# A change to a kernel

A Trainium2 kernel in Tile for eight cores. Each change is traced through the code before it is run; then its result is given, and at the end why.

## The inputs

From the reference program:

~~~python
kernel_name = 'mk_macaron_d1_jaxref_r8_36e828'
~~~

The reference program's inputs, by name, type and shape, before any split over the cores:

~~~text
L0_attn_x: bfloat16 [4, 1024, 128]
L0_attn_W_qkv: bfloat16 [128, 128]
L0_attn_W_o: bfloat16 [128, 128]
L0_ffn_ln_g: bfloat16 [128]
L0_ffn_ln_b: bfloat16 [128]
L0_ffn_router_w: bfloat16 [128, 8]
L0_ffn_eg: bfloat16 [8, 128]
L0_ffn_eb: bfloat16 [8, 128]
L0_ffn_W1: bfloat16 [8, 128, 512]
L0_ffn_b1: bfloat16 [8, 512]
L0_ffn_W2: bfloat16 [8, 128, 512]
L0_ffn_b2: bfloat16 [8, 512]
L0_ffn_Wo: bfloat16 [8, 512, 128]
L0_ffn_bo: bfloat16 [8, 128]
~~~

## The kernel

This version passes the check below.

~~~python
import concourse.bass as bass
import concourse.tile as tile
from concourse import mybir
from concourse.dve_ops import TENSOR_ADD_SAT, TENSOR_MUL_SAT
from concourse.libnrt import (
    PhysicalAddress,
    get_dma_mask_from_physical,
    logical_to_physical_core_id,
)
from concourse.kernels.custom_comms.operand import DstId, remote_transfer
A = mybir.ActivationFunctionType
OP = mybir.AluOpType
F32 = mybir.dt.float32
F32R = mybir.dt.float32r
BF = mybir.dt.bfloat16
F16 = mybir.dt.float16
EPS = 1e-5
NE = 8
G8 = [list(range(8))]
ISQ = 1.0 / 8.0**0.5
def input_shard_spec():
    return {
        "L0_attn_x": (("core_a", "core_b"), "hbm", None),
        "L0_attn_W_qkv": ("hbm", None),
    }
def send(tc, cc, sem, target, src, slot, neng, only=None):
    for arm in tc.SwitchCoreId([mybir.EngineType.Pool], n=512):
        rank = arm.logical % 8
        tgt = target(rank)
        if tgt is None:
            continue
        dst = logical_to_physical_core_id(arm.logical - rank + tgt, arm.node_id_4, trn_type="TRN2")
        pa = PhysicalAddress.from_phys(dst)
        mask = get_dma_mask_from_physical(arm.pa.phys, dst)
        engines = [e for e in range(16) if mask >> e & 1]
        engines = engines[(rank * neng) % len(engines):][:neng] if neng < len(engines) else engines
        cc.remote_dma_fused(
            [
                remote_transfer(
                    dst_ids=[DstId(rid=pa.rid, pnc=pa.pnc)],
                    dma_engine_mask=sum(1 << e for e in engines),
                    remote_sem=sem.sem,
                    src=src,
                    dst=slot(rank),
                )
            ]
        )
def kernel(tc, ins, outs):
    nc = tc.nc
    x_in, w_qkv, w_o = ins["L0_attn_x"], ins["L0_attn_W_qkv"], ins["L0_attn_W_o"]
    g_in, b_in, r_in = ins["L0_ffn_ln_g"], ins["L0_ffn_ln_b"], ins["L0_ffn_router_w"]
    eg_in, eb_in = ins["L0_ffn_eg"], ins["L0_ffn_eb"]
    w1_in, b1_in, w2_in, b2_in = ins["L0_ffn_W1"], ins["L0_ffn_b1"], ins["L0_ffn_W2"], ins["L0_ffn_b2"]
    wo_in, bo_in = ins["L0_ffn_Wo"], ins["L0_ffn_bo"]
    out = outs[0]
    with tc.sbuf_pool(name="const", bufs=1) as cp:
        def ct(shape, dt, name):
            return cp.tile(shape, dt, name=name)
        xb = ct([128, 4, 128], BF, "xb")
        nc.sync.dma_start(out=xb[:], in_=x_in[0].rearrange("(p c) d -> p c d", c=4))
        gb = ct([128, 2, 128], BF, "gb")
        nc.scalar.dma_start(out=gb[:, 0, :], in_=g_in[:].partition_broadcast(128))
        nc.scalar.dma_start(out=gb[:, 1, :], in_=b_in[:].partition_broadcast(128))
        stage = ct([88, 128], BF, "stage")
        nc.sync.dma_start(out=stage[64:72, :], in_=eg_in[:, :])
        nc.sync.dma_start(out=stage[72:80, :], in_=eb_in[:, :])
        nc.scalar.dma_start(out=stage[32:64, :], in_=b2_in.rearrange("e (c h) -> (e c) h", h=128))
        nc.sync.dma_start(out=stage[0:32, :], in_=b1_in.rearrange("e (c h) -> (e c) h", h=128))
        rt = ct([128, NE], BF, "rt")
        nc.scalar.dma_start(out=rt[:], in_=r_in[:, :])
        nc.sync.dma_start(out=stage[80:88, :], in_=bo_in[:, :])
        b1row = ct([128, NE * 4, 128], BF, "b1row")
        nc.vector.memset(b1row[:], 0.0)
        nc.scalar.dma_start(out=b1row[0:1], in_=b1_in.rearrange("(o e) (c h) -> o (e c) h", o=1, h=128))
        mhalf = ct([128, 4], F32, "mhalf")
        nc.vector.memset(mhalf[:], -0.5)
        warm = ct([128, 1], F32, "warm")
        nc.vector.memset(warm[:], 0.0)
        nc.scalar.activation(warm[:], warm[:], A.Silu)
        ident = ct([128, 128], F32, "ident")
        nc.vector.memset(ident[:], 0.0)
        nc.gpsimd.affine_select(out=ident[:], in_=ident[:], compare_op=OP.not_equal, fill=1.0, base=0, pattern=[[-1, 128]], channel_multiplier=1)
        identb = ct([128, 128], BF, "identb")
        nc.vector.tensor_copy(identb[:], ident[:])
        identh = ct([128, 128], F16, "identh")
        nc.vector.tensor_copy(identh[:], ident[:])
        identr = ct([128, 128], F32R, "identr")
        nc.vector.tensor_copy(identr[:], ident[:])
        ones = ct([128, 512], BF, "ones")
        nc.vector.memset(ones[:], 1.0)
        lim = ct([128, 2], F32, "lim")
        nc.vector.memset(lim[:, 0:1], 1e4)
        nc.vector.memset(lim[:, 1:2], -1e4)
        hmask = ct([128, 2], F32, "hmask")
        nc.vector.memset(hmask[:], 0.0)
        for k in range(4):
            nc.vector.memset(hmask[32 * k : 32 * k + 32, k % 2 : k % 2 + 1], 1.0)
        neg20 = ct([128, 1], F32, "neg20")
        nc.vector.memset(neg20[:], -20.0)
        gbf = ct([128, 2, 128], F32, "gbf")
        nc.vector.tensor_copy(gbf[:], gb[:])
        rtf = ct([128, NE], F32, "rtf")
        nc.vector.tensor_copy(rtf[:], rt[:])
        x0 = ct([128, 4, 128], F32, "x0")
        nc.vector.tensor_copy(x0[:], xb[:])
        b2c = ct([128, 32], F32, "b2c")
        b2r = ct([128, 32], F32, "b2r")
        ege = ct([128, 24], F32, "ege")
        gdram = {t: nc.dram_tensor("gates" + t, [NE, 4, 128], F32) for t in "12"}
        with tc.psum_pool(name="ps0", bufs=1) as pp:
            st = pp.tile([128, 88], BF, name="st")
            nc.tensor.transpose(st[:], stage[:], identb[0:88, 0:88])
            nc.vector.tensor_copy(ege[:], st[:, 64:88])
            nc.vector.tensor_copy(b2r[:], st[:, 32:64])
            nc.vector.tensor_scalar(b2c[:], st[:, 32:64], 20.0, None, op0=OP.add)
        def stats(wp, src, tag):
            mv = wp.tile([128, 4, 2], F32, name="mv" + tag)
            for c in range(4):
                bs = wp.tile([128, 6], F32, name=f"bs{c}")
                nc.vector.bn_stats(bs[:], src[:, c, :])
                nc.vector.bn_aggr(mv[:, c, :], bs[:])
            return mv
        def rstd(wp, mv, s1, s2, tag):
            v = wp.tile([128, 4], F32, name="v" + tag)
            nc.vector.tensor_scalar(v[:], mv[:, :, 1], s1, s2, op0=OP.mult, op1=OP.add)
            r = wp.tile([128, 4], F32, name="r" + tag)
            nc.gpsimd.tensor_tensor(r[:], v[:], mhalf[:], op=OP.pow)
            return r
        def normalize(dst, src, mv, r):
            for c in range(4):
                nc.vector.tensor_scalar(dst[:, c, :], src[:, c, :], mv[:, c, 0:1], r[:, c : c + 1], op0=OP.subtract, op1=OP.mult)
        def load_weights(lo, hi):
            for e in range(lo, hi):
                nc.gpsimd.dma_start(out=w2[:, e, :], in_=w2_in[e])
                nc.gpsimd.dma_start(out=w1[:, e, :], in_=w1_in[e])
                nc.gpsimd.dma_start(out=wo[:, e], in_=wo_in[e].rearrange("(c h) d -> h c d", h=128))
        def ffn(xsrc, acc, tag):
            with tc.sbuf_pool(name="f" + tag, bufs=1) as wp, tc.sbuf_pool(name="fw" + tag, bufs=3) as hp, tc.sbuf_pool(name="fy" + tag, bufs=4) as yp_:
                xeT = [wp.tile([128, 512], F32R, name=f"xe{e}") for e in range(NE)]
                G = wp.tile([128, NE, 512], F32, name="G")
                accT = wp.tile([128, 512], F32, name="accT")
                if tag == "1":
                    load_weights(0, 1)
                with tc.psum_pool(name="pr" + tag, bufs=1) as pp:
                    mv = stats(wp, xsrc, "a")
                    r = rstd(wp, mv, 1.0 + EPS, EPS * EPS, "a")
                    xf = wp.tile([128, 4, 128], F32, name="xf")
                    xc = wp.tile([128, 4, 128], F32, name="xc")
                    for c in range(4):
                        nc.vector.scalar_tensor_tensor(xc[:, c, :], xsrc[:, c, :], mv[:, c, 0:1], gbf[:, 0, :], op0=OP.subtract, op1=OP.mult)
                    for c in range(4):
                        nc.vector.scalar_tensor_tensor(xf[:, c, :], xc[:, c, :], r[:, c : c + 1], gbf[:, 1, :], op0=OP.mult, op1=OP.add)
                    mv2 = stats(wp, xf, "b")
                    r2 = rstd(wp, mv2, 1.0, EPS, "b")
                    if tag == "1":
                        load_weights(1, NE)
                    z = wp.tile([128, 4, 128], F32, name="z")
                    normalize(z, xf, mv2, r2)
                    zps = pp.tile([128, 512], F32, name="zps")
                    xps = pp.tile([128, 512], F32, name="xps")
                    for c in range(4):
                        nc.tensor.transpose(xps[:, c * 128 : c * 128 + 128], xf[:, c, :], ident[:])
                    for c in range(4):
                        nc.tensor.transpose(zps[:, c * 128 : c * 128 + 128], z[:, c, :], ident[:])
                    nc.vector.tensor_scalar(xeT[0][:], zps[:], ege[:, 0:1], ege[:, 8:9], op0=OP.mult, op1=OP.add)
                    xT = wp.tile([128, 4, 128], F32, name="xT")
                    nc.scalar.copy(xT[:], xps[:].rearrange("p (c t) -> p c t", c=4))
                    zT = wp.tile([128, 512], F32, name="zT")
                    nc.scalar.copy(zT[:], zps[:])
                    for e in range(1, NE):
                        nc.gpsimd.tensor_scalar(xeT[e][:], zT[:], ege[:, e : e + 1], ege[:, 8 + e : 9 + e], op0=OP.mult, op1=OP.add)
                    lps = pp.tile([128, 4, NE], F32, name="lps")
                    for c in range(4):
                        nc.tensor.matmul(lps[:, c, :], xT[:, c, :], rtf[:], start=True, stop=True)
                    lg = wp.tile([128, 4, NE], F32, name="lg")
                    nc.vector.tensor_copy(lg[:], lps[:])
                    top = wp.tile([128, 4, 8], F32, name="top")
                    for c in range(4):
                        nc.vector.max(top[:, c, :], lg[:, c, :])
                    d = wp.tile([128, 4], F32, name="d")
                    nc.vector.tensor_tensor(d[:], top[:, :, 0], top[:, :, 1], op=OP.subtract)
                    t = wp.tile([128, 4, 1], F32, name="t")
                    nc.scalar.activation(t[:, :, 0], d[:], A.Tanh, scale=0.5)
                    g2 = wp.tile([128, 4, 1], F32, name="g2")
                    nc.vector.tensor_scalar(g2[:], t[:], -0.25, 0.25, op0=OP.mult, op1=OP.add)
                    t2 = wp.tile([128, 4, 1], F32, name="t2")
                    nc.vector.tensor_scalar(t2[:], t[:], 0.5, None, op0=OP.mult)
                    a1 = wp.tile([128, 4, NE], F32, name="a1")
                    nc.vector.tensor_tensor(a1[:], lg[:], top[:, :, 1:2].to_broadcast([128, 4, NE]), op=OP.is_ge)
                    nc.vector.tensor_tensor(a1[:], a1[:], g2[:].to_broadcast([128, 4, NE]), op=OP.mult)
                    gate = wp.tile([128, NE, 4], F32, name="gate")
                    gv = gate[:].rearrange("p e c -> p c e")
                    nc.vector.tensor_tensor(gv, lg[:], top[:, :, 0:1].to_broadcast([128, 4, NE]), op=OP.is_ge)
                    nc.vector.tensor_tensor(gv, gv, t2[:].to_broadcast([128, 4, NE]), op=OP.mult)
                    nc.vector.tensor_tensor(gv, gv, a1[:], op=OP.add)
                    gT = pp.tile([32, 128], F32, name="gT")
                    nc.tensor.transpose(gT[:], gate[:].rearrange("p e c -> p (e c)"), ident[:])
                    gS = wp.tile([32, 128], F32, name="gS")
                    nc.vector.tensor_copy(gS[:], gT[:])
                    nc.sync.dma_start(out=gdram[tag].rearrange("e c p -> (e c) p"), in_=gS[:])
                    for e in range(NE):
                        nc.sync.dma_start(out=G[:, e], in_=gdram[tag][e].rearrange("c p -> (c p)").partition_broadcast(128))
                with tc.psum_pool(name="ph" + tag, bufs=3) as pp, tc.psum_pool(name="py" + tag, bufs=2) as py:
                    for e in range(NE):
                        hs = []
                        for j in range(2):
                            p2 = pp.tile([128, 2, 512], F32, name="ph")
                            p1 = pp.tile([128, 2, 512], F32, name="ph")
                            for k in range(2):
                                c = 2 * j + k
                                nc.tensor.matmul(p2[:, k, :], w2[:, e, c * 128 : c * 128 + 128], xeT[e][:], start=True, stop=True)
                            for k in range(2):
                                c = 2 * j + k
                                nc.tensor.matmul(p1[:, k, :], b1row[:, e * 4 + c, :], ones[:], start=True, stop=False)
                                nc.tensor.matmul(p1[:, k, :], w1[:, e, c * 128 : c * 128 + 128], xeT[e][:], start=False, stop=True)
                            u = hp.tile([128, 2, 512], F32, name="u")
                            s = hp.tile([128, 2, 512], F32, name="s")
                            h = hp.tile([128, 2, 512], F32R, name="h")
                            i = e * 4 + 2 * j
                            if False:
                                nc.vector.custom_op(TENSOR_ADD_SAT, out=u[:], in0=p2[:], in1=b2r[:, i : i + 2].unsqueeze(2).to_broadcast([128, 2, 512]), s0=20.0, s1=-20.0)
                                nc.scalar.activation(s[:], u[:], A.Silu)
                                nc.vector.custom_op(TENSOR_MUL_SAT, out=h[:], in0=s[:], in1=p1[:], s0=1e4, s1=-1e4)
                            else:
                                for k in range(2):
                                    nc.scalar.activation(u[:, k, :], p2[:, k, :], A.Relu, bias=b2c[:, i + k : i + k + 1])
                                nc.scalar.activation(s[:], u[:], A.Silu, bias=neg20[:])
                                v = hp.tile([128, 2, 512], F32, name="v")
                                nc.vector.scalar_tensor_tensor(v[:], s[:], 20.0, p1[:], op0=OP.min, op1=OP.mult)
                                nc.vector.tensor_scalar(h[:], v[:], 1e4, -1e4, op0=OP.min, op1=OP.max)
                            hs.append(h)
                        yp = py.tile([128, 512], F32, name="yp")
                        for c in range(4):
                            nc.tensor.matmul(yp[:], wo[:, e, c, :], hs[c // 2][:, c % 2, :], start=(c == 0), stop=(c == 3))
                        yc = yp_.tile([128, 512], F32, name="yc")
                        nc.vector.custom_op(TENSOR_ADD_SAT, out=yc[:], in0=yp[:], in1=ege[:, 16 + e : 17 + e].to_broadcast([128, 512]), s0=1e4, s1=-1e4)
                        eng = nc.vector if e == NE - 1 else nc.gpsimd
                        dst = accT if e == 0 else yc
                        eng.tensor_tensor(dst[:], yc[:], G[:, e], op=OP.mult)
                        if e:
                            eng.tensor_tensor(accT[:], accT[:], yc[:], op=OP.add)
                    xp = py.tile([128, 4, 128], F32, name="yp")
                    for c in range(4):
                        nc.tensor.transpose(xp[:, c, :], accT[:, c * 128 : c * 128 + 128], ident[:])
                    for c in range(4):
                        nc.vector.tensor_tensor(acc[:, c, :], xp[:, c, :], xsrc[:, c, :], op=OP.add)
        w1 = ct([128, NE, 512], F32R, "w1")
        w2 = ct([128, NE, 512], F32R, "w2")
        wo = ct([128, NE, 4, 128], F32R, "wo")
        every = ct([128, 8, 512], BF, "every")
        x1 = ct([128, 4, 128], F32, "x1")
        ffn(x0, x1, "1")
        wq = ct([64, 128], BF, "wq")
        nc.sync.dma_start(out=wq[:], in_=w_qkv[:, :])
        half = nc.sync.partition_id() % 2
        wot = ct([128, 2, 64], BF, "wot")
        nc.sync.dma_start(out=wot[:, 0, :], in_=w_o[:, bass.ds(half * 64, 64)])
        nc.sync.dma_start(out=wot[:, 1, :], in_=w_o[:, bass.ds(64 - half * 64, 64)])
        nc.gpsimd.memset(every[:], 0.0)
        x2 = ct([128, 4, 128], F32, "x2")
        wqT = ct([128, 64], BF, "wqT")
        wqp = ct([128, 2, 4, 32], BF, "wqp")
        wotT = ct([128, 128], BF, "wotT")
        nc.vector.memset(wqp[:], 0.0)
        with tc.psum_pool(name="psw", bufs=1) as pp:
            t1 = pp.tile([128, 64], BF, name="t1")
            nc.tensor.transpose(t1[:], wq[:], identb[0:64, 0:64])
            nc.vector.tensor_copy(wqT[:], t1[:])
            nc.vector.tensor_copy(wqp[:, :, :, 0:8].rearrange("p g k f -> p (g k) f"), wqT[:].rearrange("p (h f) -> p h f", f=8))
            t2 = pp.tile([128, 128], BF, name="t2")
            nc.tensor.transpose(t2[:], wot[:].rearrange("p a f -> p (a f)"), identb[:])
            nc.vector.tensor_copy(wotT[:], t2[:])
        with tc.sbuf_pool(name="att", bufs=1) as ap, tc.sbuf_pool(name="ep", bufs=1) as ep, tc.sbuf_pool(name="fin", bufs=2) as fp:
            mv = stats(ap, x1, "q")
            r = rstd(ap, mv, 1.0, EPS, "q")
            n1 = ap.tile([128, 4, 128], F16, name="n1")
            normalize(n1, x1, mv, r)
            nc.scalar.activation(warm[:], x1[:, 0, 0:1], A.Exp, scale=0.0)
            nT = ap.tile([128, 512], F16, name="nT")
            nTo = ap.tile([128, 512], F16, name="nTo")
            with tc.psum_pool(name="pn", bufs=1) as pp:
                nps = pp.tile([128, 512], F16, name="nps")
                for c in range(4):
                    nc.tensor.transpose(nps[:, c * 128 : c * 128 + 128], n1[:, c, :], identh[:])
                nc.vector.tensor_copy(nT[:], nps[:])
            with tc.collective(replica_groups=G8, shared_outs=[nTo[:]], sems=1, alternate_barrier_sems=True) as cc:
                send(tc, cc, cc.sems[0], lambda r: r ^ 1, nT[:], lambda r: nTo[:], 16)
                cc.wait_inc(cc.sems[0], 16, acquire=[nTo[:]])
            qT = [[ap.tile([128, 512], F16, name=f"qT{g}{hf}") for hf in range(2)] for g in range(2)]
            qz = [[ap.tile([128, 2, 512], F16, name=f"qz{g}{hf}") for hf in range(2)] for g in range(2)]
            va = [ap.tile([128, 4, 8, 32], F16, name=f"va{hf}") for hf in range(2)]
            at = ap.tile([128, 2, 4, 64], F16, name="at")
            ato = ap.tile([128, 4, 64], F16, name="ato")
            nc.gpsimd.memset(va[0][:], 1.0)
            nc.gpsimd.memset(va[1][:], 1.0)
            with tc.psum_pool(name="pS", bufs=2) as pS, tc.psum_pool(name="pT", bufs=1) as pT, tc.psum_pool(name="pO", bufs=1) as pO:
                def project_q(hf, nt, g):
                    qp = pO.tile([128, 512], F32, name="O0")
                    nc.tensor.matmul(qp[:], wqp[:, g].rearrange("p k f -> p (k f)"), nt[:], start=True, stop=True)
                    nc.vector.tensor_copy(qT[g][hf][:], qp[:])
                    if (hf, g) == (0, 0):
                        nc.scalar.activation(qz[g][hf][:, 0, :], qp[:], A.Copy, scale=hmask[:, 0:1])
                    else:
                        nc.vector.tensor_scalar(qz[g][hf][:, 0, :], qT[g][hf][:], hmask[:, 0:1], None, op0=OP.mult)
                    nc.vector.tensor_scalar(qz[g][hf][:, 1, :], qT[g][hf][:], hmask[:, 1:2], None, op0=OP.mult)
                def project_v(hf, nt):
                    vp = pO.tile([128, 4, 64], F32, name="O1")
                    for c in range(4):
                        nc.tensor.matmul(vp[:, c, :], nt[:, c * 128 : c * 128 + 128], wqT[:], start=True, stop=True)
                    nc.vector.tensor_copy(va[hf][:, :, :, 0:8], vp[:].rearrange("p c (h f) -> p c h f", f=8))
                def unit(g, E, i, lo, hi, kp):
                    hj = lo // 512
                    S = pS.tile([128, 2, 512], F32, name="S")
                    for k in range(2):
                        nc.tensor.matmul(
                            S[:, k, 0 : hi - lo],
                            qz[g][i // 4][64 * k : 64 * k + 64, kp, 128 * (i % 4) : 128 * (i % 4) + 128],
                            qT[g][hj][64 * k : 64 * k + 64, lo - 512 * hj : hi - 512 * hj],
                            start=True,
                            stop=True,
                            tile_position=(64 * k, 0),
                        )
                    nc.scalar.activation(E[i // 2][hj][:, i % 2, kp::2, lo - 512 * hj : hi - 512 * hj], S[:, :, 0 : hi - lo], A.Exp, scale=ISQ)
                def flip(E, i, hj):
                    js = [jj for jj in range(4 * hj, 4 * hj + 4) if jj > i]
                    T = pT.tile([128, 2, 16, 64], BF, name="T")
                    for b in range(4 * len(js)):
                        jj, k = js[b // 4], b % 4
                        for r in range(2):
                            nc.tensor.transpose(
                                T[:, r, b, :],
                                E[i // 2][hj][64 * r : 64 * r + 64, i % 2, k, 128 * (jj % 4) : 128 * (jj % 4) + 128],
                                identb[64 * r : 64 * r + 64, 64 * r : 64 * r + 64],
                                tile_position=(64 * r, 0),
                            )
                    for jp in sorted({jj // 2 for jj in js}):
                        sub = [jj for jj in js if jj // 2 == jp]
                        b0, nb, p0 = 4 * js.index(sub[0]), 4 * len(sub), sub[0] % 2
                        nc.vector.tensor_copy(
                            E[jp][i // 4][:, p0:2, :, 128 * (i % 4) : 128 * (i % 4) + 128].rearrange("p j k (r q) -> p (j k) r q", r=2),
                            T[:, :, b0 : b0 + nb, :].rearrange("p r b q -> p b r q"),
                        )
                def av(g, E, O, i, nh, first, last):
                    for k in range(4):
                        nc.tensor.matmul(
                            O[32 * k : 32 * k + 32, :],
                            va[i // 4][:, i % 4, 4 * g + k, :],
                            E[i // 2][nh][:, i % 2, k, :],
                            start=first,
                            stop=last,
                            tile_position=(0, 32 * k),
                            skip_group_check=True,
                        )
                def finish1(g, O):
                    Os = fp.tile([128, 512], F32, name="Os")
                    nc.vector.tensor_copy(Os[:], O[:])
                    return Os
                def finish2(g, Os, nh):
                    D = pT.tile([128, 8, 4, 32], F32, name="T")
                    for c in range(4):
                        nc.tensor.transpose(D[:, c].rearrange("p k f -> p (k f)"), Os[:, 128 * c : 128 * c + 128], ident[:])
                    rc = fp.tile([128, 4, 4, 1], F32, name="rc")
                    nc.vector.reciprocal(rc[:], D[:, 0:4, :, 8:9])
                    nc.vector.tensor_tensor(
                        at[:, nh, :, 32 * g : 32 * g + 32].rearrange("p c (k f) -> p c k f", f=8),
                        D[:, 0:4, :, 0:8],
                        rc[:].to_broadcast([128, 4, 4, 8]),
                        op=OP.mult,
                    )
                HI = range(4, 8)
                TA = [(i, 128 * i, 512) for i in range(4)]
                TB = [(i, 512, 1024) for i in range(4)]
                TC = [(i, 128 * i, 1024) for i in HI]
                Es, Os_ = {}, {}
                def tiles(g):
                    if g not in Es:
                        Es[g] = [[ep.tile([128, 2, 4, 512], BF, name=f"E{i}_{h}") for h in range(2)] for i in range(4)]
                        Os_[g] = [None, None]
                    return Es[g]
                def do_av(g, i, nh, first, last):
                    if first:
                        Os_[g][nh] = pO.tile([128, 512], F32, name=f"O{nh}")
                    av(g, Es[g], Os_[g][nh], i, nh, first, last)
                    if last:
                        Os_[g][nh] = finish1(g, Os_[g][nh])
                def do_f2(g, nh):
                    finish2(g, Os_[g][nh], nh)
                    if (g, nh) == (1, 1):
                        with tc.collective(replica_groups=G8, shared_outs=[ato[:]], sems=1, alternate_barrier_sems=True) as cc:
                            send(tc, cc, cc.sems[0], lambda r: r ^ 1, at[:, 1].rearrange("p c f -> p (c f)"), lambda r: ato[:].rearrange("p c f -> p (c f)"), 16)
                            cc.wait_inc(cc.sems[0], 16, acquire=[ato[:]])
                order = [(0, s, "A") for s in TA] + [(0, s, "B") for s in TB] + [(0, s, "C") for s in TC]
                order += [(1, s, "B") for s in TB] + [(1, s, "C") for s in TC] + [(1, s, "A") for s in TA]
                left = {(g, nh): 8 for g in range(2) for nh in range(2)}
                avq, f2q = [], []
                def push(n, g, i, nh):
                    k = left[g, nh]
                    left[g, nh] -= 1
                    avq.append((n, g, i, nh, k == 8, k == 1))
                def avstep(n, m):
                    while m and avq and avq[0][0] <= n:
                        _, g, i, nh, first, last = avq.pop(0)
                        do_av(g, i, nh, first, last)
                        if last:
                            f2q.append((n + 1, g, nh))
                        m -= 1
                def f2step(n):
                    while f2q and f2q[0][0] <= n:
                        do_f2(*f2q.pop(0)[1:])
                proj = {0: (project_v, 0, nT), 1: (project_q, 1, nTo, 0), 2: (project_v, 1, nTo), 3: (project_q, 0, nT, 1), 4: (project_q, 1, nTo, 1)}
                with tc.manual_schedule(engines={mybir.EngineType.PE}):
                    project_q(0, nT, 0)
                    flips = []
                    for n, (g, (i, lo, hi), kind) in enumerate(order):
                        E = tiles(g)
                        unit(g, E, i, lo, hi, 0)
                        avstep(n, 2)
                        unit(g, E, i, lo, hi, 1)
                        while flips:
                            flip(*flips.pop(0))
                        if n in proj:
                            proj[n][0](*proj[n][1:])
                        if hi // 128 > i + 1:
                            flips.append((E, i, lo // 512))
                        f2step(n)
                        if len(avq) > 4:
                            avstep(n, 1)
                        push(max(n + 1, 5), g, i, 0 if kind == "A" else 1)
                        if kind == "B" and i == 3:
                            for m in HI:
                                push(n + 2, g, m, 0)
                    n = len(order)
                    for f in flips:
                        flip(*f)
                    avstep(n + 9, 99)
                    f2step(n + 99)
            with tc.psum_pool(name="pz", bufs=1) as pp:
                af = ap.tile([128, 4, 128], F16, name="af")
                nc.vector.tensor_copy(af[:, :, 64:128], ato[:])
                nc.vector.tensor_copy(af[:, :, 0:64], at[:, 0])
                aps = pp.tile([128, 4, 128], F16, name="aps")
                for c in range(4):
                    nc.tensor.transpose(aps[:, c, :], af[:, c, :], identh[:])
                aT = ap.tile([128, 4, 128], F16, name="aT")
                nc.vector.tensor_copy(aT[:], aps[:])
                for c in range(4):
                    op = pp.tile([128, 128], F32, name=f"op{c}")
                    nc.tensor.matmul(op[:], aT[:, c, :], wotT[:], start=True, stop=True)
                    nc.vector.tensor_tensor(x2[:, c, :], op[:], x1[:, c, :], op=OP.add)
                nc.scalar.activation(warm[:], x2[:, 0, 0:1], A.Silu)
        res = ct([128, 4, 128], BF, "res")
        ffn(x2, res, "2")
        with tc.collective(replica_groups=G8, shared_outs=[every[:]], sems=1, alternate_barrier_sems=True) as cc:
            sem = cc.sems[0]
            for arm in tc.SwitchCoreId([mybir.EngineType.Pool], n=512):
                rank = arm.logical % 8
                dst = logical_to_physical_core_id(arm.logical - rank, arm.node_id_4, trn_type="TRN2")
                pa = PhysicalAddress.from_phys(dst)
                mask = get_dma_mask_from_physical(arm.pa.phys, dst)
                engines = [e for e in range(16) if mask >> e & 1][:8]
                cc.remote_dma_fused(
                    [
                        remote_transfer(
                            dst_ids=[DstId(rid=pa.rid, pnc=pa.pnc)],
                            dma_engine_mask=sum(1 << e for e in engines),
                            remote_sem=sem.sem,
                            src=res[:].rearrange("p c d -> p (c d)"),
                            dst=every[:, rank, :],
                        )
                    ]
                )
                if rank == 0:
                    cc.wait_inc(sem, 64, acquire=[every[:]])
        nc.sync.dma_start(out=out.rearrange("b (h p c) d -> p (b h) (c d)", h=2, p=128), in_=every[:])
~~~

## The check

Each version is built for the chip and then run in the instruction-level simulator with its race detector on. The run must end, and the outputs must be finite and agree with the reference within bounds. A version can fail by a data race, a semaphore race, a deadlock, NaN or inf, wrong values, a read of memory that it has not written, or a refusal by the build. The simulator fills memory that was never written with NaN and refuses most reads of bytes that still belong to an earlier tile. Tile gives a tile its slot at its first write; tiles of one tag take their slots in the order in which the code first writes them, while other ready work may be reordered; a deadlock over slots is found when the kernel is built. The race detector takes semaphore waits and drains, with what follows from them, as order. Queue order serves between TensorE's matmuls and transposes, except in the row-tile case below; on another engine it does not order a compute instruction's write after an earlier compute instruction's read, whatever the distance. It also counts as data races, when nothing orders them, two engines on one PSUM bank and 32-partition quadrant, reads included; two matmuls from different row tiles of one tiling mode into one bank and quadrant; and two Pool instructions in which different Q7 cores both read or both write the same 16 partitions, the cores being counted from each operand's start partition. A wait on an engine's compute instruction covers its earlier compute instructions. Most reads of SBUF or PSUM bytes last written under another tensor's name are refused, padding included.

## Change 1, to the kernel above

~~~diff
--- before.py
+++ after.py
@@ -356,14 +356,14 @@
                     nc.vector.tensor_copy(Os[:], O[:])
                     return Os
                 def finish2(g, Os, nh):
-                    D = pT.tile([128, 8, 4, 32], F32, name="T")
+                    D = pO.tile([128, 4, 4, 32], F32, name=f"O{nh}")
                     for c in range(4):
                         nc.tensor.transpose(D[:, c].rearrange("p k f -> p (k f)"), Os[:, 128 * c : 128 * c + 128], ident[:])
                     rc = fp.tile([128, 4, 4, 1], F32, name="rc")
-                    nc.vector.reciprocal(rc[:], D[:, 0:4, :, 8:9])
+                    nc.vector.reciprocal(rc[:], D[:, :, :, 8:9])
                     nc.vector.tensor_tensor(
                         at[:, nh, :, 32 * g : 32 * g + 32].rearrange("p c (k f) -> p c k f", f=8),
-                        D[:, 0:4, :, 0:8],
+                        D[:, :, :, 0:8],
                         rc[:].to_broadcast([128, 4, 4, 8]),
                         op=OP.mult,
                     )
@@ -414,8 +414,8 @@
                     for n, (g, (i, lo, hi), kind) in enumerate(order):
                         E = tiles(g)
                         unit(g, E, i, lo, hi, 0)
+                        unit(g, E, i, lo, hi, 1)
                         avstep(n, 2)
-                        unit(g, E, i, lo, hi, 1)
                         while flips:
                             flip(*flips.pop(0))
                         if n in proj:
@@ -423,8 +423,6 @@
                         if hi // 128 > i + 1:
                             flips.append((E, i, lo // 512))
                         f2step(n)
-                        if len(avq) > 4:
-                            avstep(n, 1)
                         push(max(n + 1, 5), g, i, 0 if kind == "A" else 1)
                         if kind == "B" and i == 3:
                             for m in HI:
~~~

### Trace

1. The diff, hunk by hunk.
 - `finish2`: `D` leaves pool `pT`, tag "T", for pool `pO`, tag `O{nh}`, and shrinks from [128, 8, 4, 32] to [128, 4, 4, 32] F32. The reciprocal and the multiply index it in full.
 - Main loop: the second `unit(g, E, i, lo, hi, 1)` moves ahead of `avstep(n, 2)`.
 - Main loop: `if len(avq) > 4: avstep(n, 1)` is removed.

2. Space and shape of `D`. 4·4·32·4 = 2048 bytes, exactly one bank. `S` takes 4096 bytes, two banks, times bufs=2, so 4 banks. `T` in BF is 2·16·64·2 = 4096 bytes, 2 banks. O0 and O1 take one each. The total is 8 banks, which fits. Each transpose writes `D[:, c]`, 128 columns, and all four c are written, so the `8:9` and `0:8` reads see written bytes. The shapes agree with `rc`.

3. The moved `unit`. Does the second S write before the av work harm anything? The kp=1 call fills `E[...][:, i % 2, 1::2, ...]`, and entries for that i are pushed only at the end of the trip. For g=1 at n=12 it writes tags E0_1; their g=0 readers are the av calls for i=0,1, nh=1, which step 4 places at n=7, and a flip at n=5 and 6. Both lie earlier on PE. The two S tiles use the two slots of `pS`, each freed by its Exp. No cycle follows from this move.

4. With the extra `avstep` gone, at most two av calls run per trip. The queue by hand, written (ready n, g, i, nh):
 - Pushed at n=0..3: (5,0,0..3,0). At n=4..7: (5,0,0,1), (6,0,1,1), (7,0,2,1), (8,0,3,1), then (9,0,4..7,0). At n=8..11: (9,0,4,1), (10,0,5,1), (11,0,6,1), (12,0,7,1). At n=12: (13,1,0,1).
 - Popped at n=5: i=0,1 of (0,0). n=6: i=2,3 of (0,0). n=7: i=0,1 of (0,1). n=8: i=2,3 of (0,1). n=9: i=4,5 of (0,0). n=10: i=6,7 of (0,0), the last, so `f2q` gets (11,0,0). n=11: i=4,5 of (0,1). n=12: i=6,7 of (0,1), the last, so `f2q` gets (13,0,1).
 The flips needed are in time: the one appended at n=10 for i=6 is issued at n=11, before i=7 is used at n=12.

5. Tag O0 around the first `finish2`. At n=11 `f2step(11)` makes D for (0,0) in O0. The O tile of (0,0) was read out by `finish1`, `nc.vector.tensor_copy(Os[:], O[:])`, at n=10. The next O0 tile, (1,0), starts only from entries pushed at n=15 with n+2 = 17. O0 is free for D, and the question closes for this tile.

6. Tag O1 around the second `finish2`. Can a new accumulator take O1 before D does? At n=13 the trip runs unit, unit, `avstep(13, 2)`, then flips, then `f2step(13)`. The head of `avq` is (13,1,0,1), pushed at n=12 with `max(n + 1, 5)` = 13, and `avq[0][0] <= n` holds. Eight entries were left for (1,1), so `first` is true and `Os_[g][nh] = pO.tile(..., name=f"O{nh}")` makes a new O1, written by the av matmuls at once. Its predecessor O1 of (0,1) was released by `finish1` at n=12, so this tile gets the single slot.

7. Later in that trip `f2step(13)` finds (13,0,1) and calls `finish2(0, Os, 1)`, whose `D` is also tag O1 with bufs=1. Its first write is a PE transpose, which needs the slot held by the O1 of (1,1). That slot is released after `finish1(1, ...)`, which follows the last av of (1,1).

8. When is that last av? Continuing: n=14, 15, 16 take i=1,2,3 of (1,1), one each; n=17, 18 take i=4..7 of (1,0); n=19 takes i=4,5 of (1,1); n=20 takes i=6,7, the last. Those matmuls come after D's transposes in PE program order. The block is `tc.manual_schedule(engines={mybir.EngineType.PE})`, so PE keeps the written order. D's transposes wait for a release that depends on PE work behind them: a closed cycle.

9. Can reordering escape it? Tiles of one tag are first written in code order, so D cannot pass the O1 tile of (1,1), and the scheduled PE stream cannot bring the av calls of n=20 ahead of n=13. bufs=1 offers no second slot. In the version before, D used tag "T", whose slot did not depend on open accumulators.

10. Remaining places: D of (1,1) at n=21 follows a finished O1, and (1,0) ends in the tail with `avstep(n + 9, 99)` before `f2step(n + 99)`. Neither adds a fault.

11. Forecast: the slot cycle on O1 at n=13 is independent of timing and is met while the kernel is built, before any data could be wrong. The version should fail as a deadlock over slots.

Verdict before the run: it deadlocks (chance of passing: 3 in 100).

### Result

The version deadlocked.

~~~text
concourse.bass_interp.DeadlockException: Deadlock detected!
Tile O1_1825 (needed by I-1826, InstMatmult from kernel.py::361) is waiting for a slot of tag 'O1' (without tag= or offset=, a tile's tag is its name) of pool 'pO' (bufs=1); all of that tag's slots are held by O1_1785.
If the tiles on a line above must be live at the same time, raise bufs= for their tag or give some of them another tag.
Core 0, ins I-1827, InstMatmult from kernel.py::361 deadlocked waiting for instruction I-1826, InstMatmult from kernel.py::361 to start in instruction I-1827
Core 0, ins I-1828, InstMatmult from kernel.py::361 deadlocked waiting for instruction I-1826, InstMatmult from kernel.py::361 to start in instruction I-1828
Core 0, ins I-1831, InstReciprocal from kernel.py::363 deadlocked waiting for instruction I-1826, InstMatmult from kernel.py::361 to complete in instruction I-1831
Core 0, ins I-1831, InstReciprocal from kernel.py::363 deadlocked waiting for instruction I-1828, InstMatmult from kernel.py::361 to complete in instruction I-1831
Core 0, ins I-1831, InstReciprocal from kernel.py::363 deadlocked waiting for instruction I-1829, InstMatmult 
~~~

## Trying a fix

Steps 6 to 9 found it. O1_1825 is the `D` of (0,1) at n=13, and I-1826 its first transpose. O1_1785, the holder, is the (1,1) accumulator that `avstep(13, 2)` opened. `f2step(n)` must precede `avstep(n, 2)`, so `D` takes and releases O1 first.

~~~diff
--- before.py
+++ after.py
@@ -416,4 +416,5 @@
                         unit(g, E, i, lo, hi, 0)
                         unit(g, E, i, lo, hi, 1)
+                        f2step(n)
                         avstep(n, 2)
                         while flips:
@@ -423,5 +424,4 @@
                         if hi // 128 > i + 1:
                             flips.append((E, i, lo // 512))
-                        f2step(n)
                         push(max(n + 1, 5), g, i, 0 if kind == "A" else 1)
                         if kind == "B" and i == 3:
~~~

`f2q` entries are ready at n + 1, so each `D` now comes before any av call of its trip: n=11 on O0, n=13 and n=21 on O1, and the tail on O0. Each follows its own `finish1` with no accumulator open on the tag. The (1,1) accumulator then waits only for the multiply of `D`. The banks stay at eight, and the flips still precede their av calls. A race hidden by the deadlock is the remaining risk. Chance of passing: 92 in 100.

The patched version passed the check.

The run confirms that `D` on tag O1 builds and runs once `f2step(n)` precedes `avstep(n, 2)`; it was not run on a chip. The patch cures the fault and keeps all parts of the change. It gives up an overlap: the one av call of n=13 waits for the reads of `D`. "each `D` now comes before any av call of its trip" holds at n=11, 13 and 21 but not in the tail, where `avstep(n + 9, 99)` still comes before `f2step(n + 99)`; there `D` is safe because `finish1` has already read out the O0 accumulator. "waits only for the multiply" holds for the slot; those matmuls also read `E` from the Exp of n=12. Returning `D` to "T" would undo that part.

## Why change 1 failed

The deciding rule is that a tag with `bufs=1` holds one live tile, and its tiles take the slot in the order in which the code first writes them. The first half stands in the code and in the message, the second in the check's text. The cycle closes because `tc.manual_schedule` keeps the PE order, in which the av calls that the holder still needs before its release come behind the transposes of `D`. Before the change `D` had tag "T" in `pT`, apart from O0 and O1, so an open accumulator could not keep it waiting.

On a chip. The build stops while the instructions are being ordered, so no program exists and nothing reaches a chip.

The trace in hindsight. Steps 6 to 9 decided it, through the right cause, and their trip numbers recount, as do the bank sum of step 2 and the E0_1 readers of step 3 at n=5, 6 and 7.

One sentence of step 3 is too wide: "entries for that i are pushed only at the end of the trip" holds for the half that the trip's `unit` fills. The nh=0 entries for i=4..7 are already queued at n=7, and those for i=0..3 before their "B" trips with g=0, but they read `E[...][0]`, another tile, so the step's conclusion stands.

The result settles that the build finds the slot cycle on O1. It does not test step 10, where the patched version shows no fault.

To carry over. When scratch moves into an accumulator's single-slot tag, list the first write and the release of every tile of that tag in issue order, and check that the release of each tile needs no work that is kept behind the first write of the next one. Where `tc.manual_schedule` keeps the PE order, as here, a deferred use of the scratch may come before the next accumulator opens or after that accumulator has been read out, but not in between.
